# A change to a kernel

A Trainium2 kernel in raw Bass. Each change is traced through the code before it is run; then its result is given, and at the end why.

## The inputs

From the reference program:

~~~python
kernel_name = 'mk_adj_preln_d2_adj_r2_489404'
_drawn_inputs = setup_inputs
def setup_inputs(seed: int=0):
    np.random.seed(seed)
    _w = jnp.asarray
    def _rec_inputs():
        import jax
        import jax.numpy as jnp
        _gk = jax.random.key(seed)
        x = -0.0002928 + 1 * jax.random.normal(jax.random.fold_in(_gk, 1), (8192, 256), jnp.float32)
        _a = jax.random.bernoulli(jax.random.fold_in(_gk, 2), 0.000244141, (8192, 8192))
        adj = _a.astype(jnp.int32)
        return (x, adj)
    x, adj = _rec_inputs()
    def _L0_gnn_setup():
        import jax, jax.numpy as jnp
        import numpy as np
        N = 4096
        D_IN = 256
        D_OUT = 256
        key = jax.random.key(seed)
        k1, k2, k3, k4 = jax.random.split(key, 4)
        node_feats = jax.random.normal(k1, (N, D_IN), dtype=jnp.float32)
        adj_matrix = jax.random.randint(k2, (N, N), 0, 2, dtype=jnp.int32)
        w_self = jax.random.normal(k3, (D_OUT, D_IN), dtype=jnp.float32) * D_IN ** (-0.5)
        w_neigh = jax.random.normal(k4, (D_OUT, D_IN), dtype=jnp.float32) * D_IN ** (-0.5)
        return {'node_feats': node_feats, 'adj_matrix': adj_matrix, 'w_self': w_self, 'w_neigh': w_neigh}
    _L0_gnn_all = _L0_gnn_setup()
    _L0_gnn_in = {k: v for k, v in _L0_gnn_all.items() if k in ('w_self', 'w_neigh')}
    del _L0_gnn_all
    def _L1_gnn_setup():
        import jax, jax.numpy as jnp
        import numpy as np
        NEG_SLOPE = 0.2
        N, IN_DIM, OUT_DIM, N_HEADS = (2048, 256, 256, 4)
        D_K = OUT_DIM // N_HEADS
        key = jax.random.key(seed)
        k1, k2, k3, k4, k5 = jax.random.split(key, 5)
        H = jax.random.normal(k1, (N, IN_DIM), dtype=jnp.float32)
        A = jax.random.randint(k2, (N, N), 0, 2, dtype=jnp.int32)
        W = jax.random.normal(k3, (IN_DIM, OUT_DIM), dtype=jnp.float32) * (1.0 / np.sqrt(IN_DIM))
        a_l = jax.random.normal(k4, (N_HEADS, D_K), dtype=jnp.float32) * 0.1
        a_r = jax.random.normal(k5, (N_HEADS, D_K), dtype=jnp.float32) * 0.1
        return {'H': H, 'A': A, 'W': W, 'a_l': a_l, 'a_r': a_r}
    _L1_gnn_all = _L1_gnn_setup()
    _L1_gnn_in = {k: v for k, v in _L1_gnn_all.items() if k in ('W', 'a_l', 'a_r')}
    del _L1_gnn_all
    return {'x': x, 'adj': adj, 'L0_gnn_w_self': _L0_gnn_in['w_self'], 'L0_gnn_w_neigh': _L0_gnn_in['w_neigh'], 'L1_gnn_W': _L1_gnn_in['W'], 'L1_gnn_a_l': _L1_gnn_in['a_l'], 'L1_gnn_a_r': _L1_gnn_in['a_r']}
def setup_inputs(seed=0):
    import zlib
    import numpy as np
    out = dict(_drawn_inputs(seed))
    spreads = {}
    factors = {'L1_gnn_a_l': 32.675}
    for name, (base, spread) in spreads.items():
        noise = np.random.default_rng([zlib.crc32(name.encode()), seed]).standard_normal(out[name].shape)
        drawn = base * np.exp(spread * noise) if base else spread * noise
        out[name] = jnp.asarray(drawn.astype(out[name].dtype))
    for name, factor in factors.items():
        out[name] = (out[name] * factor).astype(out[name].dtype)
    return out
~~~

## The kernel

This version passes the check below. Parts that the changes do not touch are left out, as marked.

~~~python
from contextlib import ExitStack
import concourse.bass as bass
from concourse import mybir
import numpy as np
F32 = mybir.dt.float32
I32 = mybir.dt.int32
U32 = mybir.dt.uint32
U8 = mybir.dt.uint8
F8 = mybir.dt.float8e5
ALU = mybir.AluOpType
ACT = mybir.ActivationFunctionType
AX = mybir.AxisListType
P = 128
EPS = 1e-5
# ... lines 15 to 29 stand in the diff
LOW_EXP = 111
EXP_MASK = 0x7F800000
FAR = 1e30
def preln_gnn_gat_kernel(nc, x, adj, w_self, w_neigh, w_gat, a_l, a_r, out):
    N, D = x.shape
    HEADS, DK = a_l.shape
    TILES = N // P
    HALF = N // 2
    DC = D // P
    ROW = D + 2 * HEADS
    SR, SL = D, D + HEADS
    XCH = 8
    assert D == 2 * P and HEADS * DK == D
    SORT, UPD, OH, ST, SCORE, MIX = 9, 4, 5, 4, 5, 4
# ... lines 44 to 46 left out
    PAIR = 2 * FOUND
    SORTED = PAIR
    KEYS = SORTED + FOUND
    KEPT = SORTED + SLOTS
# ... lines 51 to 56 stand in the diff
    row_dram = nc.dram_tensor("row_table", [N, ROW], F32, kind="Internal").ap()
    x_tiles, out_tiles, row_tiles = (a.rearrange("(t p) d -> p t d", p=P) for a in (x, out, row_dram))
    adj_tiles = adj.rearrange("(t p) m -> p t m", p=P)
    with ExitStack() as ctx:
        def sb(name, shape, dt=F32):
            return ctx.enter_context(nc.sbuf_tensor(name, shape, dt))
# ... lines 63 to 69 left out
        A = [big[:, s * HALF:(s + 1) * HALF] for s in range(HALVES)]
# ... lines 71 to 73 left out
        used = [0]
        def of_big(*shape):
            width = int(np.prod(shape))
            used[0] += width
            part = bigf[:, used[0] - width:used[0]]
            if len(shape) == 1:
                return part
            if len(shape) == 2:
                return part.rearrange("p (a b) -> p a b", b=shape[1])
            return part.rearrange("p (a b c) -> p a b c", b=shape[1], c=shape[2])
        at = (HALVES - 1) * HALF
# ... lines 85 to 87 left out
        X = sb("x_rows", [P, TILES, D])
        keys_all = sb("keys_all", [P, TILES, SLOTS])
        stat0 = sb("stat0", [P, TILES, 6])
        mean0 = sb("mean0", [P, TILES])
        rstd0 = sb("rstd0", [P, TILES])
        nmr0 = sb("nmr0", [P, TILES])
        tmp0 = sb("tmp0", [P, TILES])
        h0c = sb("h0_columns", [P, TILES])
        ident = sb("ident", [P, P])
        ones = sb("ones", [P, P])
        eps = sb("eps", [P, 1])
        pack_w = sb("pack_w", [P, BLOCKS_IN, P], F8)
        offset_base = sb("offset_base", [P, FOUND])
        rown = sb("rown", [P, TILES])
        h0r = sb("h0_rows", [TILES, P])
# ... lines 103 to 111 stand in the diff
                                                    for i, n in enumerate((TILES, TILES, TILES, TILES, PAIRS)))
# ... lines 113 to 121 stand in the diff
        found = ring("found", [P, FOUND], U32)
# ... lines 123 to 126 left out
        keys = ring("keys", [P, KEYS])
        rest = ring("rest", [P, PAIR])
        valid = ring("valid", [P, MARKS])
        beyond = ring("beyond", [P, EXTRA + 1])
        above = ring("above", [P, 1])
        from_first = [sb("from_first", [P, CHUNKS * P])] * RING
        mapT = ring("mapT", [P, CHUNKS * P], depth=2)
        map_ = ring("map", [P, CHUNKS * P])
# ... lines 135 to 140 left out
        junk1 = sb("junk1", [P, EXTRA])
# ... lines 142 to 150 left out
        rows = ring("rows", [P, ROW], depth=2)
        p_u = [ps(f"p_u{i}") for i in range(RING)]
        p_hT, p_gT, p_row, p_cnt = ps("p_hT"), ps("p_gT"), ps("p_row"), ps("p_cnt")
        p_pack = ps("p_pack")
        p_first, p_map, p_edge = p_u
        FIRST_AT = CHUNKS * SLOTS
# ... lines 157 to 164 left out
        pool_consts = sem("pool_consts")
# ... lines 166 to 170 left out
        valid_ready, extras_counted, flagged = sem("valid_ready"), sem("extras_counted"), sem("flagged")
        direct_ready, beyond_ready, extra_ready = sem("direct_ready"), sem("beyond_ready"), sem("extra_ready")
        first_ready, map_step, spread_ready, onehot_step = (
            sem("first_ready"), sem("map_step"), sem("spread_ready"), sem("onehot_step"))
        map_turned, map_copied, map_kept = sem("map_turned"), sem("map_copied"), sem("map_kept")
        h0g_clear = sem("h0g_clear")
        h0_in = [sem(f"h0_in{i}") for i in range(RING)]
        h_ready, h_turned, hT_ready, u_ready = sem("h_ready"), sem("h_turned"), sem("hT_ready"), sem("u_ready")
# ... lines 179 to 182 left out
        row_out = [sem(f"row_out{i}") for i in range(RING)]
        def wait_alone(eng, sem, value):
            if not isinstance(value, int):
                value = eng.to_reg(value)
                eng.wait_ge(consts, 1)
            eng.wait_ge(sem, value)
        def steps(depth, total):
            def num(k, r):
                return k * depth + r
            def later_round(k):
                return not isinstance(k, int) or k > 0
            def run(eng, *stages):
                def step(k, r):
                    for stage, lag in stages:
                        if not isinstance(k, int) or 0 <= num(k, r) - lag < total:
                            stage(k + (r - lag) // depth, (r - lag) % depth)
                for t in range(total + max(lag for _, lag in stages)):
# ... lines 200 to 207 stand in the diff
                             ).then_inc(x_in[c], 16)
            def load(k, r):
                for s in range(2):
                    n = 2 * num(k, r) + s
                    if n >= HALVES:
                        sp.wait_ge(unloaded, n + 1 - HALVES)
                    elif n == HALVES - 1:
# ... lines 215 to 242 stand in the diff
            pool.wait_ge(h0_out, 16)
            def gather(k, r):
# ... lines 245 to 247 left out
                nc.gpsimd.memset(h0g[r][:, 0:DIRECT], 0.0).then_inc(h0g_clear, 1)
                wait_alone(pool, h0g_clear, t + 1)
                def ask(j):
                    nc.gpsimd.indirect_dma_start(
                        out=h0g[r][:, j:j + 1], out_offset=None, in_=h0_dram[:, :],
                        in_offset=bass.IndirectOffsetOnAxis(ap=nbr[r][:, j:j + 1], axis=0),
                        bounds_check=N - 1, oob_is_err=False).then_inc(h0_in[r], 16)
# ... lines 255 to 261 left out
        def vector_fill_lists(dve):
# ... lines 263 to 265 left out
            nc.vector.memset(extra_ids[:], 0.0)
            nc.vector.memset(onehot_all[:], 0.0)
# ... lines 268 to 274 stand in the diff
            for c in range(TILES // XCH):
# ... lines 276 to 318 left out
            def sort(k, r):
                t = num(k, r)
                def step(ins, n):
                    ins.then_inc(sort_step, 1)
                    if n < SORT:
                        wait_alone(dve, sort_step, t * SORT + n)
# ... lines 325 to 336 left out
                both = offset[r][:].rearrange("p (a j) -> p a j", a=1).broadcast_to([P, 2, FOUND])
# ... lines 338 to 342 left out
                step(nc.vector.max(keys[r][:, SORTED + 8:KEYS], rest[r][:]), 9)
            def mark(k, r):
# ... lines 345 to 351 stand in the diff
                t = num(k, r)
                def step(ins, n):
                    ins.then_inc(onehot_step, 1)
                    wait_alone(dve, onehot_step, t * OH + n)
# ... lines 356 to 369 stand in the diff
                def step(ins, n):
                    ins.then_inc(map_step, 1)
                    if n < ST:
                        wait_alone(dve, map_step, t * ST + n)
                if t >= 2:
                    wait_alone(dve, spread_ready, t - 1)
# ... lines 376 to 385 stand in the diff
                def step(ins, n):
                    ins.then_inc(upd_step, 1)
                    wait_alone(dve, upd_step, t * UPD + n)
# ... lines 389 to 405 left out
        def scalar_fill_lists(act):
# ... lines 407 to 433 left out
            def count_extras(k, r):
                t = num(k, r)
# ... lines 436 to 454 stand in the diff
                if later_round(k):
# ... lines 456 to 458 left out
            def first_norm(k, r):
# ... lines 460 to 467 stand in the diff
                if t >= 2:
                    act.wait_ge(u_ready, t - 1)
                nc.scalar.copy(hT[t % 2], p_hT[:, 0:D]).then_inc(hT_ready, 1)
            def deviation(k, r):
                act.wait_ge(mv_ready, num(k, r) + 1)
                nc.scalar.activation(sd1[r][:], mv1[r][:, 1:2], ACT.Sqrt, bias=eps[:]).then_inc(sd_ready, 1)
# ... lines 474 to 480 left out
            def copy_gT(k, r):
# ... lines 482 to 485 left out
                nc.scalar.copy(gT[t % 2], p_gT[:, 0:D]).then_inc(gT_ready, 1)
            def write_rows(k, r):
                t = num(k, r)
                act.wait_ge(row_ready, t + 1)
                if t >= 2:
# ... lines 491 to 502 stand in the diff
                        at_col = c * D + o * P
                        last = nc.tensor.transpose(p_u[i][:, at_col:at_col + P], raw[:, o, c * P:(c + 1) * P], ident[:])
# ... lines 505 to 511 left out
            nc.tensor.transpose(p_cnt[0:TILES, 0:P], h0c[:], ident[:]).then_inc(h0_turned, 1)
# ... lines 513 to 515 left out
            def first_places(k, r):
                t = num(k, r)
# ... lines 518 to 525 stand in the diff
                wait_alone(pe, beyond_ready, t + 1)
                for c in range(CHUNKS):
# ... lines 528 to 601 left out
        d_step, d_stats, d_sd, d_norm = (sem(f"d_{n}") for n in ("step", "stats", "sd", "norm"))
# ... lines 603 to 625 left out
        def sync_redo_dense_sums(sp):
            def load(i, t):
# ... lines 628 to 630 left out
                for s in range(2):
                    sp.dma_start(A[s], of_tile(adj_tiles[:, :, s * HALF:(s + 1) * HALF], t)).then_inc(d_in, 16)
                    sp.dma_start(h0_all[s], h0_dram[s * HALF:(s + 1) * HALF, :].rearrange("n o -> o n")
                                 .broadcast_to([P, HALF])).then_inc(d_in, 16)
            each_dense_tile(sp, load)
        def vector_redo_dense_sums(dve):
            def step(ins, n):
                ins.then_inc(list_step, 1)
# ... lines 639 to 656 stand in the diff
                    n, src, dst = n + 2, dst, src
                step(nc.vector.tensor_scalar(dense_tile[:], order, -1.0, 0.0, ALU.add, ALU.max), n + 1)
# ... lines 659 to 661 left out
                def step(ins, n):
                    ins.then_inc(d_step, 1)
                    wait_alone(dve, d_step, i * D_STEPS + n)
# ... lines 665 to 723 left out
        self_in, rows_in, pair_out = ([sem(f"{n}{i}") for i in range(RING2)] for n in ("self_in", "rows_in", "pair_out"))
        maps_ready, placed, scattered, score_step, shifted = (
            sem(n) for n in ("maps_ready", "placed", "scattered", "score_step", "shifted"))
        exp_done, mix_step, weights_spread, edge_step, weighed, direct_weighed = (
            sem(n) for n in ("exp_done", "mix_step", "weights_spread", "edge_step", "weighed", "direct_weighed"))
        mixed, low_step, res_ready, added = (sem(n) for n in ("mixed", "low_step", "res_ready", "added"))
        pair_no, later_pair, run_pairs = steps(RING2, PAIRS)
        EDGES = 2 * CHUNKS - 1
        lists = [sb(f"lists{i}", [P, 2 * DIRECT + EDGES], U32) for i in range(RING2)]
        lists_ready = sem("lists_ready")
# ... lines 734 to 751 stand in the diff
            return bass.ds(pair_no(k, r) * 2, 2)
        def one(k, r, a):
            return bass.ds(pair_no(k, r) * 2 + a, 1)
        def heads(ap, n, groups=2):
# ... lines 756 to 763 stand in the diff
            return bank[:, 0:EDGES * EXTRA * HEADS].rearrange("p (m j h) -> p m j h", m=EDGES, j=EXTRA)
        def rows_to_edges(r, a, c):
            return maps[r][:, a, c * P:(c + 1) * P]
        def edges_to_rows(r, a, c):
            return maps[r][:, a, (CHUNKS + c) * P:(CHUNKS + c + 1) * P]
        def sync_attend_tiles(sp):
# ... lines 770 to 775 left out
            def write(k, r):
                t = pair_no(k, r)
                sp.wait_ge(res_ready, t + 1)
# ... lines 779 to 782 left out
            run_pairs(sp, (own_rows, 0), (write, 5))
# ... lines 784 to 800 stand in the diff
        def tensor_attend_tiles(pe):
            def scatter(k, r):
                t = pair_no(k, r)
                pe.wait_ge(placed, t + 1)
                pe.wait_ge(maps_ready, t + 1)
                if not (isinstance(t, int) and t == 0):
# ... lines 807 to 813 stand in the diff
                t = pair_no(k, r)
                pe.wait_ge(mix_step, (t + 1) * MIX)
                if not (isinstance(t, int) and t == 0):
                    pe.wait_ge(edge_step, (t - 1) * 2 + 1)
                for m in range(EDGES):
                    users = [(a, m - a) for a in range(2) if 0 <= m - a < CHUNKS]
                    for a, c in users:
                        last = nc.tensor.matmul(of_edges(p_spread)[:, m], rows_to_edges(r, a, c), pr[r][:, a, ROWS:CAND, :],
                                                start=(a == users[0][0]), stop=(a == users[-1][0]))
# ... lines 823 to 840 stand in the diff
        def scalar_attend_tiles(act):
            def list_rows(k, r):
                t = pair_no(k, r)
                if later_pair(k):
# ... lines 845 to 851 stand in the diff
                if later_pair(k):
                    wait_alone(act, mixed, t - RING2 + 1)
                nc.scalar.copy(maps[r], maps_all[:, two(k, r), :]).then_inc(maps_ready, 1)
            def exps(k, r):
                act.wait_ge(shifted, pair_no(k, r) + 1)
                nc.scalar.activation(pr[r], sc[r], ACT.Exp).then_inc(exp_done, 1)
# ... lines 858 to 869 stand in the diff
                return ap.rearrange("p (t o) -> p t o", o=1).broadcast_to([P, TILES, n])
# ... lines 871 to 875 left out
            nc.vector.scalar_tensor_tensor(penalty[:, :, 1:CAND], penalty[:, :, 1:CAND], -FAR, gone, ALU.mult, ALU.add
                                           ).then_inc(table_step, 1)
# ... lines 878 to 889 stand in the diff
            def score_extra(k, r):
                dve.wait_ge(scattered, pair_no(k, r) + 1)
                nc.vector.tensor_tensor(sc[r][:, :, ROWS:CAND, :], of_pair(p_ext),
                                        heads(G[r][:, :, 0, SL:SL + HEADS], EXTRA), ALU.add).then_inc(score_step, 1)
            def mask(k, r):
                wait_alone(dve, score_step, pair_no(k, r) * SCORE + 2)
                out_of_it = penalty[:, two(k, r), :].rearrange("p a (j o) -> p a j o", o=1).broadcast_to([P, 2, CAND, HEADS])
                nc.vector.tensor_tensor(sc[r], sc[r], out_of_it, ALU.add).then_inc(score_step, 1)
# ... lines 898 to 906 left out
            def sum_exps(k, r):
                dve.wait_ge(exp_done, pair_no(k, r) + 1)
                nc.vector.tensor_reduce(den[r], slots_first(pr[r]), AX.X, ALU.add).then_inc(mix_step, 1)
            def invert(k, r):
                dve.wait_ge(mix_step, pair_no(k, r) * MIX + 1)
                nc.vector.reciprocal(rden[r], den[r]).then_inc(mix_step, 1)
            def weights(k, r):
                dve.wait_ge(mix_step, pair_no(k, r) * MIX + 2)
                nc.vector.tensor_tensor(pr[r][:, :, ROWS:CAND, :], pr[r][:, :, ROWS:CAND, :], heads(rden[r], EXTRA), ALU.mult
                                        ).then_inc(mix_step, 1)
# ... lines 917 to 939 stand in the diff
                    wait_alone(dve, pair_out[r], k * 16)
                wait_alone(dve, low_step, t * 2 + 1)
                nc.vector.scalar_tensor_tensor(res[r], p_mix[r][:].rearrange("p (a d) -> p a d", a=2), 0.0,
                                               X[:, two(k, r), :], ALU.max, ALU.add).then_inc(added, 1)
            def take_low(k, r):
# ... lines 945 to 952 stand in the diff
        e_diag, e_spread, e_args, e_exps, e_turned, e_copied, e_product = (
            sem(f"e_{n}") for n in ("diag", "spread", "args", "exps", "turned", "copied", "product"))
        e_step, e_tile_step, e_low, e_low_exp, e_res, e_out = (
            sem(f"e_{n}") for n in ("step", "tile_step", "low", "low_exp", "res", "out"))
# ... lines 957 to 1005 left out
                    def step(ins, m):
                        ins.then_inc(e_step, 1)
                        wait_alone(dve, e_step, n * E_STEPS + m)
# ... lines 1009 to 1117 left out
~~~

## The check

Each version is built for the chip and then run in the instruction-level simulator with its race detector on. The run must end, and the outputs must be finite and agree with the reference within bounds. A version can fail by a data race, a semaphore race, a deadlock, NaN or inf, wrong values, a read of memory that it has not written, or a refusal by the build. The simulator fills memory that was never written with NaN and refuses most reads of bytes that still belong to an earlier tile.

## Change 1, to the kernel above

~~~diff
--- before.py
+++ after.py
@@ -15,15 +15,18 @@
 SLOPE = 0.2
 RING = 3
 RING2 = 4
+RINGQ = 2
 HALVES = 4
 FOUND = 16
 SLOTS = 12
 DIRECT = 1
 CHUNKS = 2
-LOWS = 2
 EXTRA = SLOTS - DIRECT
 CAND = SLOTS + 1
 LISTS = DIRECT + CHUNKS
+QUAD = 4
+SHARED = CHUNKS
+QUAD_LISTS = 2 * CHUNKS + 1
 ROWS = DIRECT + 1
 NOWHERE = 16384.0
 WIDE = 512
@@ -51,6 +54,7 @@
     THIRD, FULL = FOUND, 2 * FOUND
     MARKS = FULL + 2
     PAIRS = TILES // 2
+    QUADS = TILES // QUAD
     STAGING = HALVES * HALF + 2560
     EMPTY = -0.5
     h0_dram = nc.dram_tensor("h0_table", [N, 1], F32, kind="Internal").ap()
@@ -103,9 +107,9 @@
         wselfT = sb("wselfT", [P, DC, D])
         wx = sb("w_gat_and_heads", [P, DC, ROW])
         vsum = sb("w_neigh_sums", [P, D])
-        places_row = sb("places_row", [P, 3 * P])
-        places = [places_row[:, (1 - i) * P:(3 - i) * P] for i in range(2)]
-        mcol = places_row[:, P:2 * P]
+        places_row = sb("places_row", [P, 5 * P])
+        places = [places_row[:, b * P:(b + 2) * P] for b in (2, 3, 0, 1)]
+        mcol = places_row[:, 2 * P:3 * P]
         earlier = sb("earlier", [P, P])
         flat_stat = stat0[0:1].rearrange("p a b -> p (a b)")
         tile_no, listed, listed2, order, spilled = (flat_stat[:, i * TILES:i * TILES + n]
@@ -113,9 +117,9 @@
         dense_tile = sb("dense_tile", [1, TILES], I32)
         dense_sum = sb("dense_sum", [1, 1])
         dense_count = sb("dense_count", [1, 1], I32)
-        slot_at = [sb(f"slot_at{i}", [P, CHUNKS, EXTRA]) for i in range(2)]
-        extra_ids = sb("extra_ids", [P, PAIRS, 2 * CHUNKS - 1])
-        onehot_all = sb("onehot_all", [P, PAIRS, 2 * CHUNKS - 1, EXTRA])
+        slot_at = [sb(f"slot_at{i}", [P, CHUNKS, EXTRA]) for i in range(QUAD)]
+        extra_ids = sb("extra_ids", [P, QUADS, QUAD_LISTS])
+        onehot_all = sb("onehot_all", [P, QUADS, QUAD_LISTS, EXTRA])
         maps_all = sb("maps_all", [P, TILES, 2 * CHUNKS * P], U8)
         extra_all = sb("extra_all", [P, TILES])
         flags_all = sb("flags_all", [P, TILES])
@@ -200,8 +204,12 @@
                     step(t // depth, t % depth)
             return num, later_round, run
         num, later_round, run = steps(RING, TILES)
+        def tile_of(t):
+            return t if t % QUAD < 2 else t ^ 1
+        def inner(t):
+            return t % 2 == 1
         def x_tile(k, r):
-            return X[:, bass.ds(num(k, r), 1), :].rearrange("p a d -> p (a d)")
+            return X[:, tile_of(num(k, r)), :]
         def sync_fill_lists(sp):
             for c in range(TILES // XCH):
                 sp.dma_start(X[:, c * XCH:(c + 1) * XCH, :], x_tiles[:, c * XCH:(c + 1) * XCH, :]
@@ -215,28 +223,29 @@
                         sp.wait_ge(vs_copied, 1)
                         sp.wait_ge(w_copied, 2)
                         sp.wait_ge(wa_step, 4 * DC)
-                    sp.dma_start(A[n % HALVES], adj_tiles[:, num(k, r), s * HALF:(s + 1) * HALF]
+                    sp.dma_start(A[n % HALVES], adj_tiles[:, tile_of(num(k, r)), s * HALF:(s + 1) * HALF]
                                  ).then_inc(adj_in[n % HALVES], 16)
             run(sp, (load, 0))
         def gpsimd_fill_lists(pool):
             nc.gpsimd.memset(ident[:], 0.0).then_inc(pool_consts, 1)
             nc.gpsimd.iota(rown[:], [[P, TILES]], base=0, channel_multiplier=1,
                            allow_small_or_imprecise_dtypes=True).then_inc(pool_consts, 1)
-            nc.gpsimd.iota(places_row[:, P:3 * P], [[1, 2 * P]], base=0, channel_multiplier=0,
-                           allow_small_or_imprecise_dtypes=True).then_inc(pool_consts, 1)
-            nc.gpsimd.iota(places_row[:, 0:P], [[-1, P]], base=2 * P - 1, channel_multiplier=0,
-                           allow_small_or_imprecise_dtypes=True).then_inc(pool_consts, 1)
-            nc.gpsimd.iota(slot_at[0][:], [[P, CHUNKS], [-1, EXTRA]], base=0, channel_multiplier=1,
-                           allow_small_or_imprecise_dtypes=True).then_inc(pool_consts, 1)
-            nc.gpsimd.iota(slot_at[1][:, 0, :], [[-1, EXTRA]], base=2 * P - 1, channel_multiplier=-1,
-                           allow_small_or_imprecise_dtypes=True).then_inc(pool_consts, 1)
-            nc.gpsimd.iota(slot_at[1][:, 1, :], [[-1, EXTRA]], base=0, channel_multiplier=1,
-                           allow_small_or_imprecise_dtypes=True).then_inc(pool_consts, 1)
-            pool.wait_ge(pool_consts, 7)
+            def count(out, pattern, base, each):
+                nc.gpsimd.iota(out, pattern, base=base, channel_multiplier=each,
+                               allow_small_or_imprecise_dtypes=True).then_inc(pool_consts, 1)
+            count(places_row[:, 2 * P:5 * P], [[1, 3 * P]], 0, 0)
+            count(places_row[:, P:2 * P], [[1, P]], P, 0)
+            count(places_row[:, 0:P], [[-1, P]], 3 * P - 1, 0)
+            count(slot_at[0][:], [[P, CHUNKS], [-1, EXTRA]], 0, 1)
+            count(slot_at[1][:], [[P, CHUNKS], [-1, EXTRA]], P, 1)
+            count(slot_at[2][:, 0, :], [[-1, EXTRA]], 3 * P - 1, -1)
+            count(slot_at[2][:, 1, :], [[-1, EXTRA]], P, 1)
+            count(slot_at[3][:], [[-P, CHUNKS], [-1, EXTRA]], P, 1)
+            pool.wait_ge(pool_consts, 10)
             nc.gpsimd.affine_select(out=ident[:], in_=ident[:], compare_op=ALU.not_equal, fill=1.0,
                                     base=0, pattern=[[-1, P]], channel_multiplier=1).then_inc(pool_consts, 1)
             nc.gpsimd.memset(earlier[:], 1.0).then_inc(pool_consts, 1)
-            pool.wait_ge(pool_consts, 9)
+            pool.wait_ge(pool_consts, 12)
             nc.gpsimd.affine_select(out=earlier[:], in_=earlier[:], compare_op=ALU.is_gt, fill=0.0,
                                     base=0, pattern=[[1, P]], channel_multiplier=-1).then_inc(pool_consts, 1)
             pool.wait_ge(consts, 1)
@@ -268,7 +277,7 @@
             for half in range(2):
                 nc.vector.memset(offset_base[:, 8 * half:8 * half + 8], float(half * WIN - LOW_EXP * WIDE))
             nc.vector.memset(ones[:], 1.0).then_inc(consts, 1)
-            dve.wait_ge(pool_consts, 10)
+            dve.wait_ge(pool_consts, 13)
             for i in range(BLOCKS_IN):
                 last = nc.vector.tensor_scalar(pack_w[:, i, :], ident[:], float(2 ** i), None, ALU.mult, saturate=False)
             last.then_inc(weights_set, 1)
@@ -345,7 +354,7 @@
                 t = num(k, r)
                 nc.vector.tensor_scalar(valid[r][:, FULL:MARKS], tops[r][:, 7:FOUND:8], 0.0, None, ALU.is_gt)
                 wait_alone(dve, sort_step, (t + 1) * SORT)
-                nc.vector.tensor_copy(keys_all[:, bass.ds(t, 1), :].rearrange("p a j -> p (a j)"), keys[r][:, SORTED:KEPT])
+                nc.vector.tensor_copy(keys_all[:, tile_of(t), :], keys[r][:, SORTED:KEPT])
                 nc.vector.tensor_scalar(valid[r][:, 0:FOUND], keys[r][:, SORTED:KEYS], EMPTY, None, ALU.is_ge
                                         ).then_inc(valid_ready, 1)
             def name_extras(k, r):
@@ -356,14 +365,14 @@
                 if later_round(k):
                     wait_alone(dve, extra_ready, t - RING + 1)
                 wait_alone(dve, spread_ready, t + 1)
-                pair, side = t // 2, t % 2
+                quad, side = tile_of(t) // QUAD, tile_of(t) % QUAD
                 firsts = spread_ids()[:, :, EXTRA:SLOTS].broadcast_to([P, CHUNKS, EXTRA])
                 step(nc.vector.tensor_tensor(onehot[r][:], slot_at[side][:], firsts, ALU.is_equal), 1)
                 step(nc.vector.tensor_tensor(picked[r][:], onehot[r][:], spread_ids()[:, :, 0:EXTRA], ALU.mult), 2)
                 step(nc.vector.tensor_reduce(tile_ids[r][:], picked[r][:], AX.X, ALU.add), 3)
-                of_tile = onehot_all[:, pair, side:side + CHUNKS, :]
+                of_tile = onehot_all[:, quad, side:side + CHUNKS, :]
                 step(nc.vector.tensor_tensor(of_tile, of_tile, onehot[r][:], ALU.add), 4)
-                ids = extra_ids[:, pair, side:side + CHUNKS]
+                ids = extra_ids[:, quad, side:side + CHUNKS]
                 step(nc.vector.tensor_tensor(ids, ids, tile_ids[r][:], ALU.min), 5)
             def map_extras(k, r):
                 t = num(k, r)
@@ -376,10 +385,15 @@
                     wait_alone(dve, map_turned, t - 1)
                     wait_alone(dve, map_kept, (t - 2) * 2 + 2)
                 wait_alone(dve, first_ready, t + 1)
-                step(nc.vector.tensor_copy(beyond[r][:, EXTRA:EXTRA + 1], p_edge[:, FIRST_AT:FIRST_AT + 1]), 1)
-                step(nc.vector.tensor_tensor(above[r][:], beyond[r][:, EXTRA:EXTRA + 1], extra_all[:, bass.ds(t, 1)], ALU.add), 2)
-                at_place = places[t % 2]
-                step(nc.vector.tensor_scalar(from_first[r][:], at_place, beyond[r][:, EXTRA:EXTRA + 1], None, ALU.is_ge), 3)
+                first = beyond[r][:, EXTRA:EXTRA + 1]
+                if inner(t):
+                    step(nc.vector.scalar_tensor_tensor(first, p_edge[:, FIRST_AT + 1:FIRST_AT + 2], float(P),
+                                                        p_edge[:, FIRST_AT:FIRST_AT + 1], ALU.max, ALU.add), 1)
+                else:
+                    step(nc.vector.tensor_copy(first, p_edge[:, FIRST_AT:FIRST_AT + 1]), 1)
+                step(nc.vector.tensor_tensor(above[r][:], first, extra_all[:, bass.ds(tile_of(t), 1)], ALU.add), 2)
+                at_place = places[tile_of(t) % QUAD]
+                step(nc.vector.tensor_scalar(from_first[r][:], at_place, first, None, ALU.is_ge), 3)
                 step(nc.vector.scalar_tensor_tensor(mapT[t % 2][:], at_place, above[r][:], from_first[r][:], ALU.is_lt, ALU.mult), 4)
             def update(k, r):
                 t = num(k, r)
@@ -436,19 +450,19 @@
                 wait_alone(act, valid_ready, t + 1)
                 if not (isinstance(t, int) and t == 0):
                     wait_alone(act, flagged, t)
-                nc.scalar.activation(junk1[:], valid[r][:, DIRECT:SLOTS], ACT.Copy, accum_out=extra_all[:, bass.ds(t, 1)]
+                nc.scalar.activation(junk1[:], valid[r][:, DIRECT:SLOTS], ACT.Copy, accum_out=extra_all[:, bass.ds(tile_of(t), 1)]
                                      ).then_inc(extras_counted, 1)
                 nc.scalar.activation(junk2[:, SLOTS:MARKS], valid[r][:, SLOTS:MARKS], ACT.Copy,
-                                     accum_out=flags_all[:, bass.ds(t, 1)]).then_inc(flagged, 1)
+                                     accum_out=flags_all[:, bass.ds(tile_of(t), 1)]).then_inc(flagged, 1)
             def keep_maps(k, r):
                 t = num(k, r)
                 if later_round(k):
                     wait_alone(act, u_ready, t - RING + 1)
                 wait_alone(act, map_turned, t + 1)
                 nc.scalar.copy(map_[r][:], p_map[:, 0:CHUNKS * P]).then_inc(map_copied, 1)
-                nc.scalar.copy(maps_all[:, t, 0:CHUNKS * P], mapT[t % 2][:]).then_inc(map_kept, 1)
+                nc.scalar.copy(maps_all[:, tile_of(t), 0:CHUNKS * P], mapT[t % 2][:]).then_inc(map_kept, 1)
                 wait_alone(act, map_copied, t + 1)
-                nc.scalar.copy(maps_all[:, t, CHUNKS * P:2 * CHUNKS * P], map_[r][:]).then_inc(map_kept, 1)
+                nc.scalar.copy(maps_all[:, tile_of(t), CHUNKS * P:2 * CHUNKS * P], map_[r][:]).then_inc(map_kept, 1)
             def pick_extras(k, r):
                 t = num(k, r)
                 wait_alone(act, onehot_step, t * OH + 3)
@@ -460,8 +474,8 @@
                 t = num(k, r)
                 if t >= 2:
                     wait_alone(act, h_turned, t - 1)
-                nc.scalar.activation(h[t % 2], x_tile(k, r), ACT.Relu, bias=nmr0[:, bass.ds(t, 1)],
-                                     scale=rstd0[:, bass.ds(t, 1)]).then_inc(h_ready, 1)
+                nc.scalar.activation(h[t % 2], x_tile(k, r), ACT.Relu, bias=nmr0[:, bass.ds(tile_of(t), 1)],
+                                     scale=rstd0[:, bass.ds(tile_of(t), 1)]).then_inc(h_ready, 1)
             def copy_hT(k, r):
                 t = num(k, r)
                 act.wait_ge(h_turned, t + 1)
@@ -491,12 +505,12 @@
                     act.wait_ge(row_out[(t - 2) % RING], ((t - 2) // RING + 1) * 16)
                 nc.scalar.copy(rows[t % 2][:], p_row[:, 0:ROW]).then_inc(row_copied, 1)
                 act.wait_ge(row_copied, t + 1)
-                act.dma_start(row_tiles[:, t, :], rows[t % 2][:]).then_inc(row_out[r], 16)
+                act.dma_start(row_tiles[:, tile_of(t), :], rows[t % 2][:]).then_inc(row_out[r], 16)
             run(act, (list_neighbours, 1), (count_extras, 1), (keep_maps, 2), (pick_extras, 2),
                 (first_norm, 2), (copy_hT, 3), (copy_gT, 5), (deviation, 4), (write_rows, 6), (second_norm, 4))
         def tensor_fill_lists(pe):
             pe.wait_ge(w_in, 16 * 5)
-            pe.wait_ge(pool_consts, 10)
+            pe.wait_ge(pool_consts, 13)
             for i, raw in enumerate((w_raw, wn_raw)):
                 for c in range(DC):
                     for o in range(DC):
@@ -518,8 +532,11 @@
                 if not (isinstance(t, int) and t == 0):
                     wait_alone(pe, onehot_step, t * OH)
                 wait_alone(pe, extras_counted, t + 1)
-                nc.tensor.matmul(p_edge[:, FIRST_AT:FIRST_AT + 1], earlier[:], extra_all[:, bass.ds(t, 1)], start=True, stop=True
-                                 ).then_inc(first_ready, 1)
+                if inner(t):
+                    nc.tensor.matmul(p_edge[:, FIRST_AT + 1:FIRST_AT + 2], ones[:], extra_all[:, bass.ds(tile_of(t - 1), 1)],
+                                     start=True, stop=True)
+                nc.tensor.matmul(p_edge[:, FIRST_AT:FIRST_AT + 1], earlier[:], extra_all[:, bass.ds(tile_of(t), 1)],
+                                 start=True, stop=True).then_inc(first_ready, 1)
             def spread_extras(k, r):
                 t = num(k, r)
                 wait_alone(pe, map_step, (t + 1) * ST)
@@ -639,18 +656,25 @@
                 dve.wait_ge(list_step, n)
             dve.wait_ge(flags_summed, 1)
             step(nc.vector.tensor_copy(order, p_cnt[0:1, 0:TILES]), 1)
-            step(nc.vector.tensor_scalar(listed, p_cnt[0:1, TILES:2 * TILES], -float(P), 0.0, ALU.add, ALU.max), 2)
-            step(nc.vector.tensor_reduce(spilled, listed.rearrange("p (t a) -> p t a", a=2), AX.X, ALU.add), 3)
-            of_both = spilled.rearrange("p (t a) -> p t a", a=1).broadcast_to([1, PAIRS, 2])
-            step(nc.vector.scalar_tensor_tensor(listed.rearrange("p (t a) -> p t a", a=2), of_both, P + 0.5,
-                                                order.rearrange("p (t a) -> p t a", a=2), ALU.is_ge, ALU.add), 4)
-            step(nc.vector.tensor_scalar(listed2, listed, 0.5, None, ALU.is_gt), 5)
-            step(nc.vector.tensor_reduce(dense_sum[:], listed2, AX.X, ALU.add), 6)
-            step(nc.vector.tensor_copy(dense_count[:], dense_sum[:]), 7)
+            counts = p_cnt[0:1, TILES:2 * TILES].rearrange("p (q s) -> p q s", s=QUAD)
+            outer, within = counts[:, :, 0:QUAD:QUAD - 1], counts[:, :, 1:QUAD - 1]
+            over = listed[:, 0:PAIRS].rearrange("p (q b) -> p q b", b=2)
+            wide = listed2[:, 0:PAIRS].rearrange("p (q b) -> p q b", b=2)
+            step(nc.vector.scalar_tensor_tensor(over, outer, float(P), within, ALU.max, ALU.add), 2)
+            step(nc.vector.tensor_scalar(over, over, -float(CHUNKS * P), 0.0, ALU.add, ALU.max), 3)
+            step(nc.vector.tensor_scalar(wide, outer, CHUNKS * P + 0.5, NOWHERE, ALU.is_gt, ALU.mult), 4)
+            step(nc.vector.tensor_tensor(over, over, wide, ALU.add), 5)
+            step(nc.vector.tensor_reduce(spilled[:, 0:QUADS], over, AX.X, ALU.add), 6)
+            of_all = spilled[:, 0:QUADS].rearrange("p (q a) -> p q a", a=1).broadcast_to([1, QUADS, QUAD])
+            step(nc.vector.scalar_tensor_tensor(listed.rearrange("p (q s) -> p q s", s=QUAD), of_all, P + 0.5,
+                                                order.rearrange("p (q s) -> p q s", s=QUAD), ALU.is_ge, ALU.add), 7)
+            step(nc.vector.tensor_scalar(listed2, listed, 0.5, None, ALU.is_gt), 8)
+            step(nc.vector.tensor_reduce(dense_sum[:], listed2, AX.X, ALU.add), 9)
+            step(nc.vector.tensor_copy(dense_count[:], dense_sum[:]), 10)
             with dve.If(dve.value_load(dense_count[0:1, 0:1], min_val=0, max_val=TILES) > 0):
-                step(nc.vector.tensor_scalar(tile_no, rown[0:1, :], 1.0 / P, 1.0, ALU.mult, ALU.add), 8)
-                step(nc.vector.tensor_tensor(listed, listed2, tile_no, ALU.mult), 9)
-                n, src, dst = 9, listed, listed2
+                step(nc.vector.tensor_scalar(tile_no, rown[0:1, :], 1.0 / P, 1.0, ALU.mult, ALU.add), 11)
+                step(nc.vector.tensor_tensor(listed, listed2, tile_no, ALU.mult), 12)
+                n, src, dst = 12, listed, listed2
                 for c in range(TILES // 8):
                     step(nc.vector.max(order[:, 8 * c:8 * c + 8], src), n + 1)
                     step(nc.vector.match_replace(dst, order[:, 8 * c:8 * c + 8], src, -1.0), n + 2)
@@ -734,18 +758,22 @@
         used[0] = 0
         penalty = of_big(TILES, CAND)
         G = [of_big(2, ROWS, ROW) for _ in range(RING2)]
-        E = [of_big(EDGES, ROW) for _ in range(RING2)]
+        E = [of_big(QUAD_LISTS, ROW) for _ in range(RINGQ)]
+        W = of_big(EDGES, D)
         maps = [of_big(2, 2 * CHUNKS * P) for _ in range(RING2)]
         gone = bigf[:, used[0]:used[0] + TILES * SLOTS].rearrange("p (t j) -> p t j", j=SLOTS)
-        placed_sr, edge_w = ([of_big(EDGES, EXTRA, HEADS) for _ in range(RING2)] for _ in range(2))
+        placed_sr = [of_big(QUAD_LISTS, EXTRA, HEADS) for _ in range(RINGQ)]
+        edge_w = [of_big(EDGES, EXTRA, HEADS) for _ in range(RING2)]
         sc, sc2, pr = ([of_big(2, CAND, HEADS) for _ in range(RING2)] for _ in range(3))
         mx, den, rden = ([of_big(2, HEADS) for _ in range(RING2)] for _ in range(3))
         ew = [p_cnt[:, i * EDGES * HEADS:(i + 1) * EDGES * HEADS].rearrange("p (m h) -> p m h", m=EDGES) for i in range(RING2)]
-        direct_w = [p_pack[:, i * 2 * ROWS * HEADS:(i + 1) * 2 * ROWS * HEADS].rearrange("p (a j h) -> p a j h", a=2, j=ROWS)
-                    for i in range(RING2)]
-        low = [of_big(2, D) for _ in range(LOWS)]
+        EW_ALL = RING2 * EDGES * HEADS
+        direct_w = [p_cnt[:, EW_ALL + i * 2 * ROWS * HEADS:EW_ALL + (i + 1) * 2 * ROWS * HEADS
+                          ].rearrange("p (a j h) -> p a j h", a=2, j=ROWS) for i in range(RING2)]
+        exp_low = of_big(2, D)
+        low = p_pack[:].rearrange("p (a d) -> p a d", a=2)
         res = [of_big(2, D) for _ in range(RING2)]
-        assert used[0] <= STAGING
+        assert used[0] <= STAGING, used[0]
         p_ext, p_spread = p_hT, p_gT
         p_mix = p_u + [p_row]
         def two(k, r):
@@ -756,8 +784,22 @@
             return ap.rearrange("p a (o h) -> p a o h", o=1).broadcast_to([P, groups, n, HEADS])
         def slots_first(ap):
             return ap.rearrange("p a j h -> p a h j")
-        def onehots(k, r):
-            return onehot_all[:, pair_no(k, r)].rearrange("p m (j o) -> p m j o", o=1).broadcast_to([P, EDGES, EXTRA, HEADS])
+        def quad_no(k, r):
+            return pair_no(k, r) // 2
+        def second(r):
+            return r % 2
+        def E_of(k, r):
+            return E[quad_no(k, r) % RINGQ]
+        def lists_of(r):
+            return slice(2 * second(r), 2 * second(r) + EDGES)
+        def new_lists(r):
+            return slice(EDGES, QUAD_LISTS) if second(r) else slice(0, EDGES)
+        def new_count(r):
+            return QUAD_LISTS - EDGES if second(r) else EDGES
+        def onehots(k, r, which, n):
+            return onehot_all[:, quad_no(k, r), which].rearrange("p m (j o) -> p m j o", o=1).broadcast_to([P, n, EXTRA, HEADS])
+        def weighed_rows(k, r):
+            return E_of(k, r)[:, lists_of(r), 0:D] if second(r) else W
         def of_pair(bank):
             return bank[:, 0:2 * EXTRA * HEADS].rearrange("p (a j h) -> p a j h", a=2, j=EXTRA)
         def of_edges(bank):
@@ -784,17 +826,22 @@
             for r in range(RING2):
                 sp.wait_ge(pair_out[r], 16 * len(range(r, PAIRS, RING2)))
         def gpsimd_attend_tiles(pool):
+            def ask(r, n, dst):
+                nc.gpsimd.indirect_dma_start(
+                    out=dst, out_offset=None, in_=row_dram[:, :],
+                    in_offset=bass.IndirectOffsetOnAxis(ap=lists[r][:, n:n + 1], axis=0),
+                    bounds_check=N - 1, oob_is_err=False).then_inc(rows_in[r], 16)
             def gather(k, r):
                 t = pair_no(k, r)
                 wait_alone(pool, lists_ready, t * 2 + 2)
                 if later_pair(k):
                     wait_alone(pool, mixed, t - RING2 + 1)
-                to = [G[r][:, a, j, :] for a in range(2) for j in range(1, ROWS)] + [E[r][:, m, :] for m in range(EDGES)]
-                for n, dst in enumerate(to):
-                    nc.gpsimd.indirect_dma_start(
-                        out=dst, out_offset=None, in_=row_dram[:, :],
-                        in_offset=bass.IndirectOffsetOnAxis(ap=lists[r][:, n:n + 1], axis=0),
-                        bounds_check=N - 1, oob_is_err=False).then_inc(rows_in[r], 16)
+                for a in range(2):
+                    ask(r, a, G[r][:, a, 1, :])
+                for n, m in enumerate(range(QUAD_LISTS)[new_lists(r)]):
+                    if m == SHARED and later_pair(k):
+                        wait_alone(pool, mixed, t - RING2 + 2)
+                    ask(r, 2 * DIRECT + n, E_of(k, r)[:, m, :])
             dense_rows_written(pool)
             all_rows_written(pool)
             run_pairs(pool, (gather, 0))
@@ -807,7 +854,7 @@
                     pe.wait_ge(score_step, (t - 1) * SCORE + 2)
                 for a in range(2):
                     for c in range(CHUNKS):
-                        last = nc.tensor.matmul(of_pair(p_ext)[:, a], edges_to_rows(r, a, c), placed_sr[r][:, a + c],
+                        last = nc.tensor.matmul(of_pair(p_ext)[:, a], edges_to_rows(r, a, c), placed_sr[quad_no(k, r) % RINGQ][:, 2 * second(r) + a + c],
                                                 start=(c == 0), stop=(c == CHUNKS - 1))
                 last.then_inc(scattered, 1)
             def spread(k, r):
@@ -823,18 +870,17 @@
                 last.then_inc(weights_spread, 1)
             def mix_direct(k, r):
                 t = pair_no(k, r)
-                pe.wait_ge(direct_weighed, t + 1)
+                pe.wait_ge(direct_weighed, (t + 1) * (1 + 2 * HEADS))
                 if later_pair(k):
                     pe.wait_ge(added, t - RING2 + 1)
                 both = p_mix[r][:].rearrange("p (a d) -> p a d", a=2)
-                for j in range(ROWS):
-                    nc.tensor.matmul(both, ident[:], G[r][:, :, j, 0:D], start=(j == 0), stop=False)
+                nc.tensor.matmul(both, ident[:], G[r][:, :, 1, 0:D], start=True, stop=False)
             def mix_edges(k, r):
                 pe.wait_ge(weighed, pair_no(k, r) + 1)
                 both = p_mix[r][:].rearrange("p (a d) -> p a d", a=2)
                 for a in range(2):
                     for c in range(CHUNKS):
-                        last = nc.tensor.matmul(both[:, a], edges_to_rows(r, a, c), E[r][:, a + c, 0:D], start=False,
+                        last = nc.tensor.matmul(both[:, a], edges_to_rows(r, a, c), weighed_rows(k, r)[:, a + c], start=False,
                                                 stop=(a == 1 and c == CHUNKS - 1))
                 last.then_inc(mixed, 1)
             run_pairs(pe, (scatter, 0), (spread, 1), (mix_direct, 1), (mix_edges, 1))
@@ -845,7 +891,7 @@
                     wait_alone(act, placed, t - RING2 + 1)
                 nc.scalar.activation(lists[r][:, 0:2].rearrange("p (a j) -> p a j", a=2), keys_all[:, two(k, r), 0:1], ACT.Abs
                                      ).then_inc(lists_ready, 1)
-                nc.scalar.activation(lists[r][:, 2:2 + EDGES], extra_ids[:, t, :], ACT.Copy, bias=NOWHERE
+                nc.scalar.activation(lists[r][:, 2:2 + new_count(r)], extra_ids[:, quad_no(k, r), new_lists(r)], ACT.Copy, bias=NOWHERE
                                      ).then_inc(lists_ready, 1)
             def unfold_maps(k, r):
                 t = pair_no(k, r)
@@ -858,12 +904,12 @@
             def elu_low(k, r):
                 t = pair_no(k, r)
                 act.wait_ge(mixed, t + 1)
-                if t >= LOWS:
-                    wait_alone(act, res_ready, t - LOWS + 1)
-                flat = low[t % LOWS].rearrange("p a d -> p (a d)")
+                flat = exp_low.rearrange("p a d -> p (a d)")
                 nc.scalar.activation(flat, p_mix[r][:], ACT.Exp).then_inc(low_step, 1)
                 wait_alone(act, low_step, t * 2 + 1)
-                nc.scalar.activation(flat, flat, ACT.Relu, bias=1.0, scale=-1.0).then_inc(low_step, 1)
+                if t >= 1:
+                    wait_alone(act, res_ready, t)
+                nc.scalar.activation(p_pack[:], flat, ACT.Relu, bias=1.0, scale=-1.0).then_inc(low_step, 1)
             run_pairs(act, (list_rows, 0), (unfold_maps, 2), (elu_low, 4), (exps, 2))
         def vector_attend_tiles(dve):
             def per_tile(ap, n):
@@ -878,12 +924,13 @@
             dve.wait_ge(table_step, 2)
             def place(k, r):
                 t = pair_no(k, r)
-                dve.wait_ge(rows_in[r], (k + 1) * (2 * DIRECT + EDGES) * 16)
+                n, new = new_count(r), new_lists(r)
+                dve.wait_ge(rows_in[r], (k + 1) * (2 * DIRECT + n) * 16)
                 if later_pair(k):
-                    dve.wait_ge(scattered, t - RING2 + 1)
+                    dve.wait_ge(scattered, t - 2)
                 wait_alone(dve, self_in[r], k * 16 + 16)
-                nc.vector.tensor_tensor(placed_sr[r], onehots(k, r), heads(E[r][:, :, SR:SR + HEADS], EXTRA, EDGES), ALU.mult
-                                        ).then_inc(placed, 1)
+                nc.vector.tensor_tensor(placed_sr[quad_no(k, r) % RINGQ][:, new], onehots(k, r, new, n),
+                                        heads(E_of(k, r)[:, new, SR:SR + HEADS], EXTRA, n), ALU.mult).then_inc(placed, 1)
             def score_direct(k, r):
                 nc.vector.tensor_tensor(sc[r][:, :, 0:ROWS, :], G[r][:, :, :, SR:SR + HEADS],
                                         heads(G[r][:, :, 0, SL:SL + HEADS], ROWS), ALU.add).then_inc(score_step, 1)
@@ -917,23 +964,35 @@
                 nc.vector.tensor_tensor(direct_w[r], pr[r][:, :, 0:ROWS, :], heads(rden[r], ROWS), ALU.mult
                                         ).then_inc(mix_step, 1)
             def weigh_direct(k, r):
-                dve.wait_ge(mix_step, (pair_no(k, r) + 1) * MIX)
-                rows_by_head = G[r][:, :, :, 0:D].rearrange("p a j d -> p (a j) d").rearrange("p n (h k) -> p n h k", h=HEADS)
-                w = direct_w[r].rearrange("p a j h -> p (a j) h").rearrange("p n (h o) -> p n h o", o=1
-                                                                            ).broadcast_to([P, 2 * ROWS, HEADS, DK])
+                t = pair_no(k, r)
+                dve.wait_ge(mix_step, (t + 1) * MIX)
+                rows_by_head = G[r][:, :, 1, 0:D].rearrange("p a (h k) -> p a h k", h=HEADS)
+                w = direct_w[r][:, :, 1].rearrange("p a (h o) -> p a h o", o=1).broadcast_to([P, 2, HEADS, DK])
                 nc.vector.tensor_tensor(rows_by_head, rows_by_head, w, ALU.mult).then_inc(direct_weighed, 1)
+            def add_own(k, r):
+                dve.wait_ge(direct_weighed, pair_no(k, r) * (1 + 2 * HEADS) + 1)
+                for a in range(2):
+                    for h in range(HEADS):
+                        of_head = slice(h * DK, (h + 1) * DK)
+                        nc.vector.scalar_tensor_tensor(G[r][:, a, 1, of_head], G[r][:, a, 0, of_head],
+                                                       direct_w[r][:, a, 0, h:h + 1], G[r][:, a, 1, of_head],
+                                                       ALU.mult, ALU.add).then_inc(direct_weighed, 1)
             def select(k, r):
                 t = pair_no(k, r)
                 wait_alone(dve, weights_spread, t + 1)
-                nc.vector.tensor_tensor(edge_w[r], of_edges(p_spread), onehots(k, r), ALU.mult).then_inc(edge_step, 1)
+                nc.vector.tensor_tensor(edge_w[r], of_edges(p_spread), onehots(k, r, lists_of(r), EDGES), ALU.mult).then_inc(edge_step, 1)
             def collapse(k, r):
                 dve.wait_ge(edge_step, pair_no(k, r) * 2 + 1)
                 nc.vector.tensor_reduce(ew[r], slots_first(edge_w[r]), AX.X, ALU.add).then_inc(edge_step, 1)
             def weigh_extra(k, r):
                 dve.wait_ge(edge_step, pair_no(k, r) * 2 + 2)
-                rows_by_head = E[r][:, :, 0:D].rearrange("p a (h k) -> p a h k", h=HEADS)
+                t = pair_no(k, r)
+                if not second(r) and t > 0:
+                    dve.wait_ge(mixed, t - 1)
+                rows_by_head = E_of(k, r)[:, lists_of(r), 0:D].rearrange("p a (h k) -> p a h k", h=HEADS)
                 w = ew[r].rearrange("p a (h o) -> p a h o", o=1).broadcast_to([P, EDGES, HEADS, DK])
-                nc.vector.tensor_tensor(rows_by_head, rows_by_head, w, ALU.mult).then_inc(weighed, 1)
+                nc.vector.tensor_tensor(weighed_rows(k, r).rearrange("p a (h k) -> p a h k", h=HEADS), rows_by_head, w, ALU.mult
+                                        ).then_inc(weighed, 1)
             def add_x(k, r):
                 t = pair_no(k, r)
                 if later_pair(k):
@@ -945,8 +1004,8 @@
                 t = pair_no(k, r)
                 wait_alone(dve, added, t + 1)
                 dve.wait_ge(low_step, t * 2 + 2)
-                nc.vector.tensor_tensor(res[r], res[r], low[t % LOWS], ALU.subtract).then_inc(res_ready, 1)
-            run_pairs(dve, (place, 0), (sum_exps, 1), (score_direct, 0), (invert, 1), (add_x, 3), (weights, 1), (weigh_direct, 1),
+                nc.vector.tensor_tensor(res[r], res[r], low, ALU.subtract).then_inc(res_ready, 1)
+            run_pairs(dve, (place, 0), (sum_exps, 1), (score_direct, 0), (invert, 1), (add_x, 3), (weights, 1), (weigh_direct, 1), (add_own, 1),
                 (take_low, 3), (score_extra, 0), (select, 1), (mask, 0), (collapse, 1), (leaky, 0),
                 (weigh_extra, 1), (highest, 0), (shift, 0))
         e_free, e_in, e_block_in, e_block_free = sem("e_free"), sem("e_in"), sem("e_block_in"), sem("e_block_free")
~~~

### Trace

1. The diff, in order.
- Constants: `RINGQ`, `QUAD=4`, `SHARED=2`, `QUAD_LISTS=5` enter and `LOWS` goes.
- `places_row` grows to 5P. `slot_at` has four entries. `extra_ids` and `onehot_all` become `[P, QUADS, 5, ..]`.
- `tile_of` and `inner` permute tiles in loads, statistics, keys, maps and row writes.
- The iotas become eight `count` calls; the `pool_consts` waits become 10, 12 and 13.
- `name_extras` indexes by quad and side.
- `map_extras` and `first_places` use `p_edge` column `FIRST_AT + 1`.
- The dense decision reads `p_cnt` in quads.
- Attend: E and `placed_sr` are per quad, W is added, `direct_w` moves to `p_cnt`, `low` to `p_pack`, `add_own` is added, and the waits in gather, place, `weigh_extra` and `elu_low` change.

2. Does the permutation keep neighbour order? `t if t % QUAD < 2 else t ^ 1` gives tiles 0, 1, 3, 2 for t=0..3, and 60, 61, 63, 62 for t=60..63. `inner(t)` is odd t, so tiles 1 and 2 follow their outer tiles 0 and 3. `tile_of(t - 1)` names 0 and 3. `run` hands out Python integers, so the indices are plain. It closes.

3. Do the places match the lists? `places_row` holds 383..256, then 128..255, then 0..383. `places` takes b = 2, 3, 0, 1:
- side 0: 0..255
- side 1: 128..383
- side 2: 383..256, then 128..255
- side 3: 128..255, then 0..127

`slot_at[3]` uses -P per chunk from base P, giving 128+p and p. Side 2 gives 383-p and 128+p. Both match. Sides 1 and 2 meet from opposite ends of list 2. The slice `side:side + CHUNKS` ends at 5 for side 3, the new extent.

4. `pool_consts`: memset 1, `rown` 2, eight counts 10; an affine select and a memset make 12; the last affine select makes 13. The DVE and PE waits read 13. No wait is short.

5. `first_places` for t=1: a matmul of `ones` writes `p_edge` column 25, then `earlier` writes column 24 with `start=True`. The second start clears bits of the bank, not data, so column 25 keeps its sum. `extra_all` of tile 0 is covered by `extras_counted` at t+1 = 2. The increment on the later matmul covers both, since the Trainium skill's TensorE page says matmuls complete in program order.

6. `map_extras` for t=1 then runs `nc.vector.scalar_tensor_tensor(first, p_edge[:, FIRST_AT + 1:FIRST_AT + 2], float(P), p_edge[:, FIRST_AT:FIRST_AT + 1], ALU.max, ALU.add)`. Are both inputs legal? `p_edge` comes from `p_first, p_map, p_edge = p_u`, and `p_u` is made by `ps`, so it is PSUM. Neither operand is a pointer scalar: the scalar is the immediate 128.0, and the two columns are tensor inputs. The removed line copied one PSUM column to SBUF before adding. The Trainium skill's PSUM page states that a VectorE instruction takes at most one tensor input from PSUM, and that with two the second reads as zeros with no error.

7. Consequence: `first` for every row of tile 1 becomes max(count0, 128) + 0 rather than that plus the row's prefix count. All rows start at the same place. `above` adds each row's own count, so with density 0.000244 over 8192 columns, about two neighbours a row, rows overlap on the first places. The map built from `is_ge` and `is_lt` then marks several rows in one column; `spread_extras` mixes their ids. This happens for t=1, 3, ..., 63, half the tiles. The numbers stay finite.

8. The dense decision repeats the pattern: `step(nc.vector.scalar_tensor_tensor(over, outer, float(P), within, ALU.max, ALU.add), 2)`, where `outer` and `within` are both views of `p_cnt`, PSUM. With `within` zero the overflow test undercounts, so the redo path does not reliably catch such tiles. The strided slice `0:QUAD:QUAD - 1` selects 0 and 3, in range. The alias `listed[:, 0:PAIRS]` fits 64 words.

9. E reuse. At t=4 (quad 2, buffer 0), lists 0 and 1 wait for `mixed` 1, the end of pair 0; m=2 waits for `mixed` 2, the end of pair 1. At t=5, lists 3 and 4 wait for `mixed` 2. At t=31, `mixed` 28 covers pair 27, the previous owner. The `rows_in` count is 5 transfers for even rings and 4 for odd, fixed per r, and `place` uses the same n.

10. `placed_sr` at t=4 waits `scattered` 2, covering pairs 0 and 1. W at t=2 waits `mixed` 1, so pair 0 has been read. The second pair overwrites list 2 only behind its own `edge_step` wait, and the `collapse` it waits for is issued after the first pair's `weigh_extra` in DVE order. `select` reads global lists 2..4 for odd r, matching `lists_of`.

11. Direct path: one `weigh_direct` plus eight `add_own` increments give 9 per pair; PE waits (t+1)*9. `add_own` reads its scalar from `p_cnt` as a `[P,1]` pointer, which the PSUM page does not count, with both tensors in SBUF. `direct_w` ends at 48+64 = 112 of 512 columns.

12. `low` in `p_pack`: ACT writes after `res_ready` t, so pair t-1 has been subtracted; DVE reads after `low_step` 2t+2. Could this hang? ACT at step t+4 needs `take_low(t-1)` on DVE at step t+2, which needs `elu_low(t-1)` at ACT step t+3, placed before the `exps` that DVE needs. No cycle.

13. `bigf` words: 832+4224+2640+768+4096+440+528+1248+96+512+2048 = 17432, under 18944.

14. Ranking: the two-PSUM-input instruction is met at t=1 on every schedule; nothing else stayed open. No printed line shows a refusal of it at build, though one would come earlier. By the documented zero read, the forecast is finite, wrong attention rows in inner tiles.

Verdict before the run: it gives wrong values (chance of passing: 24 in 100).

### Result

The version was refused by the build.

~~~text
AssertionError: scalar_tensor_tensor: in0 and in1 cannot both be in PSUM; an instruction reads at most one non-scalar input from PSUM (copy one to SBUF first)
  line 1174, in kernel: preln_gnn_gat_kernel(nc, *args)
  line 1143, in preln_gnn_gat_kernel: @block.vector
  line 1146, in _: vector_redo_dense_sums(dve)
  line 663, in vector_redo_dense_sums: step(nc.vector.scalar_tensor_tensor(over, outer, float(P), within, ALU.max, ALU.add), 2)
~~~

## Trying a fix

Step 8 found it: the refused line 663 passes `outer` and `within`, two PSUM views, as in0 and in1. Step 6 names the same slip in `map_extras`. Each needs one operand outside PSUM's tensor inputs, without shifting the `list_step` or `map_step` numbers.

~~~diff
--- before.py
+++ after.py
@@ -388,5 +388,5 @@
                 first = beyond[r][:, EXTRA:EXTRA + 1]
                 if inner(t):
-                    step(nc.vector.scalar_tensor_tensor(first, p_edge[:, FIRST_AT + 1:FIRST_AT + 2], float(P),
+                    step(nc.vector.scalar_tensor_tensor(first, places_row[:, P:P + 1], p_edge[:, FIRST_AT + 1:FIRST_AT + 2],
                                                         p_edge[:, FIRST_AT:FIRST_AT + 1], ALU.max, ALU.add), 1)
                 else:
@@ -656,10 +656,11 @@
                 dve.wait_ge(list_step, n)
             dve.wait_ge(flags_summed, 1)
-            step(nc.vector.tensor_copy(order, p_cnt[0:1, 0:TILES]), 1)
             counts = p_cnt[0:1, TILES:2 * TILES].rearrange("p (q s) -> p q s", s=QUAD)
             outer, within = counts[:, :, 0:QUAD:QUAD - 1], counts[:, :, 1:QUAD - 1]
             over = listed[:, 0:PAIRS].rearrange("p (q b) -> p q b", b=2)
             wide = listed2[:, 0:PAIRS].rearrange("p (q b) -> p q b", b=2)
-            step(nc.vector.scalar_tensor_tensor(over, outer, float(P), within, ALU.max, ALU.add), 2)
+            nc.vector.tensor_copy(over, within)
+            step(nc.vector.tensor_copy(order, p_cnt[0:1, 0:TILES]), 1)
+            step(nc.vector.scalar_tensor_tensor(over, outer, float(P), over, ALU.max, ALU.add), 2)
             step(nc.vector.tensor_scalar(over, over, -float(CHUNKS * P), 0.0, ALU.add, ALU.max), 3)
             step(nc.vector.tensor_scalar(wide, outer, CHUNKS * P + 0.5, NOWHERE, ALU.is_gt, ALU.mult), 4)
~~~

The dense sum now reads `within` from SBUF; its copy precedes step 1 in DVE order, so that step's wait covers it. In `map_extras`, column P of `places_row` holds 128, and the outer count becomes a pointer scalar, leaving one PSUM tensor. Both step counts stay as they were. The risk is a PSUM pointer scalar, which `add_own` also uses, or a later fault in the attend phase that the refusal hid. Chance of passing: 66 in 100.

The patched version failed with a data race.

~~~text
RaceCondition: Single-core race (core 0)
WRITE(big) without proper synchronization with prior op READ(big) which is Activation instruction #988, but this WRITE is only synchronized with Activation instructions through #987.
Prior Instruction I-11047 : ACT Activation wait:S[low_step]>=1 out=[dt.float32@p_pack_set:[[512, 128], [1, 512]]] in=[dt.float32@big_set+14872:[[18944, 128], [1, 512]], 1, -1, 0] func=ActivationFunctionType.Relu  update:S[low_step]++1
Current Instruction I-11055 : ACT Activation wait:S[mixed]>=2 out=[dt.float32@big_set+14872:[[18944, 128], [1, 512]]] in=[dt.float32@p_u1_set:[[512, 128], [1, 512]], 0, 1, 0] func=ActivationFunctionType.Exp  update:S[low_step]++1
~~~

### A second try, on top of the first

The build now accepts the kernel, so the first fault is gone and a second one it hid shows. Relu of pair 0, I-11047, reads `exp_low` (`big` at 14872) and is ACT instruction 988. Exp of pair 1, I-11055, writes the same words after only `mixed` 2, with ACT known complete through 987. With `low[t % LOWS]`, neighbouring pairs alternated buffers; the change's single `exp_low` makes every pair reuse the words of the last. The `res_ready` wait now stands behind the Exp and guards only `p_pack`. Issue order on ScalarE does not satisfy the detector for these two instructions, so with one buffer pair t's Exp needs a wait that covers `low_step` 2t, the end of pair t-1's Relu, or an explicit drain. One wait in `elu_low` supplies that and needs no second buffer.

~~~diff
--- before.py
+++ after.py
@@ -906,4 +906,6 @@
                 t = pair_no(k, r)
                 act.wait_ge(mixed, t + 1)
+                if t >= 1:
+                    wait_alone(act, low_step, t * 2)
                 flat = exp_low.rearrange("p a d -> p (a d)")
                 nc.scalar.activation(flat, p_mix[r][:], ACT.Exp).then_inc(low_step, 1)
~~~

`low_step` gains two per pair, so 2t is reached exactly when Relu of pair t-1 ends. That Relu stands earlier on ACT and needs only `res_ready` of older pairs, so the wait closes no cycle. W, E and `placed_sr` reuse is ordered by `mixed`, `weights_spread` and `scattered` chains. What remains is a fault in later pairs or in left-out lines that the race stopped the run from reaching. Chance of passing: 77 in 100.

The patched version passed the check.

The run confirms that, for the check, the build refusal and the race are gone; the patched version was not run on a chip. The patch cures both. The race is the detector's report: both accesses are on ScalarE, and no run shows whether a chip would let that Exp overwrite words the Relu had still to read. The `map_extras` edit was not tested alone, and the refusal names only the dense decision's line; no message shows whether the build would refuse the two `[P, 1]` columns in `map_extras`. In the second forecast "needs only `res_ready` of older pairs" is false: that Relu also waits for its own Exp through `wait_alone(act, low_step, t * 2 + 1)`.

## Why change 1 failed

The message itself gives the build's rule, one non-scalar PSUM input per instruction; the Trainium skill's PSUM page gives the chip's. Before the change, the dense decision's instructions and `map_extras` each took at most one input from PSUM. For the race, the check wants this buffer's next write ordered by a wait or an explicit drain after its last read's completion, directly or through a chain, even on one engine; `LOWS` buffers and a `res_ready` wait before the Exp had supplied that.

On a chip. The build refuses this version, so no program exists and nothing reaches a chip.

The trace in hindsight. The forecast was wrong in its letter, though the trace reached the cause of the refusal. Steps 7 and 8 took step 6's "the second reads as zeros with no error", which describes the chip, as what the check would meet, and step 14 ranked wrong values above a refusal because no printed line shows one. The check's own text lists a refusal by the build among the ways to fail, and both operands of the line in step 8 are plainly PSUM in the printed code. An illegal operand should have ranked at the build before any run, so step 7's effects were never reached.

Step 12 closed `low` but passed over `exp_low`, now one buffer in place of `LOWS` two, and step 14 was wrong that "nothing else stayed open". The order of reads and writes had to be checked for the new buffer too.

To carry over. When an edit gives a VectorE instruction two inputs, trace both views to their memory: two non-scalar PSUM inputs can be refused at build, while a `[P, 1]` pointer scalar is not counted. Where a skill page says the chip accepts an illegal operand silently, still ask first whether the build refuses it. When several buffers become one, look for a wait between its last read and its next write, even on one engine.
